# A change to a kernel

A Trainium2 kernel in raw Bass. Each change is traced through the code before it is run; then its result is given, and at the end why.

## The inputs

The reference program's inputs, by name, type and shape:

~~~text
x: float32 [12500, 64]
src: int32 [212500]
dst: int32 [212500]
edge_attr_32: float32 [212500, 32]
edge_type_200: int32 [212500]
L0_gnn_r: float32 [200, 64]
L0_gnn_W: float32 [64, 64]
L1_gnn_W1: float32 [64, 160]
L1_gnn_b1: float32 [64]
L1_gnn_W2: float32 [64, 64]
L1_gnn_b2: float32 [64]
L1_gnn_w_ih: float32 [192, 64]
L1_gnn_w_hh: float32 [192, 64]
L1_gnn_b_ih: float32 [192]
L1_gnn_b_hh: float32 [192]
L2_gnn_W1: float32 [64, 128]
L2_gnn_b1: float32 [128]
L2_gnn_W2: float32 [128, 64]
L2_gnn_b2: float32 [64]
L2_gnn_eps: float32 [1]
L3_gnn_W_l: float32 [64, 64]
L3_gnn_b_l: float32 [64]
L3_gnn_W_r: float32 [64, 64]
~~~

## The kernel

This version passes the check below. Parts that the changes do not touch are left out, as marked.

~~~python
from contextlib import ExitStack
import concourse.bass as bass
from concourse import mybir
ALU = mybir.AluOpType
ACT = mybir.ActivationFunctionType
AX_X = mybir.AxisListType.X
F32 = mybir.dt.float32
BF16 = mybir.dt.bfloat16
I32 = mybir.dt.int32
P = 128
N_NODES = 12500
N_EDGES = 212500
# ... lines 13 to 15 left out
J = 104
# ... lines 17 to 19 left out
GROUPS = J // JG
# ... lines 21 to 23 left out
ST = K * P
SUPERS = -(-N_EDGES // ST)
SUPERS += SUPERS % 2
HALF = SUPERS // 2
TILES = SUPERS * K
EP = TILES * P
# ... lines 30 to 42 left out
PACK = 2 * P
W = 80
ENDS = W + EDGE_F + 1
BASE_MAX = NP - P
EPS = 1e-5
RING = 4
TURNS = SUPERS // RING
LANDED = 16 * K
LAST_TILES = -(-N_EDGES // P) - (SUPERS - 1) * K
WORD = 4
GPS = 8
DSTEP = WORD * GPS
# ... lines 55 to 61 stand in the diff
PIECES = 8
PIECE_ENDS = (0, 12, 24, 36, 48, 60, 72, 85, JU)
HP = 13
RD = 4
UNITS_A = BLOCKS - 1
TURNS_A = 2 * UNITS_A
FIRST_A = TURNS - TURNS_A
TURNS_R = 1
FIRST_STEP = (FIRST_A - TURNS_R) * RING
JQ = 4
assert ENDS <= P and W % 16 == 0 and all((y * (1024 // (W // 16) + 1)) >> 10 == 16 * y // W for y in range(NP // 16))
# ... lines 73 to 79 stand in the diff
    if not (isinstance(value, int) and value <= 0):
        eng.wait_ge(sem, value)
# ... lines 82 to 92 left out
def gnn_kernel(nc, x_in, src_steps, src_rows, dst_rows, src_cols, dst_cols, edge_t, w0bd, w1ab, w1c, w2x, wihx, whx,
               w21, b21, w22, b22, eps_in, wl3, wr3b, out):
    with ExitStack() as ctx:
        def sb(c, name, shape, dt=F32):
            return c.enter_context(nc.sbuf_tensor(name, shape, dt))
        def psum(c, name, shape, dt=F32):
            return c.enter_context(nc.psum_tensor(name, shape, dt))
        def lasting_sem(name):
            return ctx.enter_context(nc.semaphore(name))
        stage_sems = []
        def sem(name):
            stage_sems.append(nc.alloc_semaphore(name=name))
            return stage_sems[-1]
# ... lines 106 to 109 left out
        u_tab = nc.dram_tensor("u_tab", [NP, F], F32).ap()
        dinv_tab = nc.dram_tensor("dinv_tab", [J, P], F32).ap()
        a_tab = nc.dram_tensor("a_tab", [NP, F], F32).ap()
        b_tab = nc.dram_tensor("b_tab", [NP, F], F32).ap()
        h2_tab = nc.dram_tensor("h2_tab", [NP, F], F32).ap()
        h3_tab = nc.dram_tensor("h3_tab", [NP, F], F32).ap()
# ... lines 116 to 123 stand in the diff
            return tab[0:NP, :].rearrange("(j p) f -> p j f", p=P)
        x_nm = sb(ctx, "x_nm", [P, J, F])
# ... lines 126 to 135 left out
        ident = sb(ctx, "ident", [P, P])
# ... lines 137 to 154 left out
        def hold(eng, semaphore, value):
            if not (isinstance(value, int) and value <= 0):
                eng.wait_ge(semaphore, value)
                eng.sem_inc(passed, 1)
# ... lines 159 to 167 left out
        class Norm:
# ... lines 169 to 178 left out
            def center(self, dve, c):
                st, cc = self.st, self.chunks[c]
                width = cc.stop - cc.start
# ... lines 182 to 185 left out
            def variance(self, dve, c):
                st, cc = self.st, self.chunks[c]
                dve.wait_ge(squared, self.chunks_before + c + 1)
                width = cc.stop - cc.start
                self.small(dve, dve.tensor_reduce(st[:, 2, cc], self.sq[:, c % 2, 0:width, :], AX_X, ALU.add))
                dve.tensor_scalar(st[:, 3, cc], st[:, 2, cc], 1.0 / F, EPS, ALU.mult, ALU.add).then_inc(var_ready, 1)
            def rescale(self, dve, c):
                st, cc = self.st, self.chunks[c]
                width = cc.stop - cc.start
                dve.wait_ge(rooted, self.chunks_before + c + 1)
                self.small(dve, dve.reciprocal(st[:, 1, cc], st[:, 4, cc]))
                dve.scalar_tensor_tensor(out=h_nm[:, cc, :], in0=h_nm[:, cc, :], scalar=0.0,
                                         in1=st[:, 1, cc, None].to_broadcast([P, width, F]), op0=ALU.max,
                                         op1=ALU.mult).then_inc(normed, 1)
            def square(self, act, c):
                cc = self.chunks[c]
# ... lines 202 to 206 left out
            def root(self, act, c):
                cc = self.chunks[c]
                act.wait_ge(var_ready, self.chunks_before + c + 1)
                nc.scalar.activation(self.st[:, 4, cc], self.st[:, 3, cc], ACT.Sqrt).then_inc(rooted, 1)
            def store(self, sp, table):
                for c, cc in enumerate(self.chunks):
                    sp.wait_ge(normed, self.chunks_before + c + 1)
                    sp.dma_start(by_node(table)[:, cc, :], h_nm[:, cc, :]).then_inc(table_stored, 16)
# ... lines 215 to 220 left out
        with ExitStack() as ph:
# ... lines 222 to 226 left out
            ends = (32, 64, 92, J)
# ... lines 228 to 237 left out
            one_lo = sb(ph, "one_lo", [P, 2, K, P, 2], BF16)
# ... lines 239 to 281 left out
            with nc.Block() as block:
                @block.sync
                def _(sp):
# ... lines 285 to 295 left out
                    for c, end in enumerate(ends):
                        cc = slice(ends[c - 1] if c else 0, end)
# ... lines 298 to 368 left out
                def _(dve):
                    n = 0
                    def step(ins):
                        nonlocal n
                        n += 1
                        ins.then_inc(prep, 1)
# ... lines 375 to 451 left out
                    for c in range(2):
                        half = slice(c * HALF, (c + 1) * HALF)
# ... lines 454 to 547 left out
        with ExitStack() as ph:
# ... lines 549 to 558 left out
            one_lo = sb(ph, "one_lo0", [P, 2, K, P], BF16)
# ... lines 560 to 582 left out
            with nc.Block() as block:
                @block.sync
                def _(sp):
# ... lines 586 to 589 left out
                    def load_windows(r, s):
                        base, more = window_parts_of(s, sp)
# ... lines 592 to 596 left out
                    for i in first_loop_last(sp, TURNS):
                        for r in range(RING):
# ... lines 599 to 602 left out
                            base, more = window_parts_of(s, sp)
# ... lines 604 to 809 left out
                def _(pool):
                    for i in first_loop_last(pool, TURNS):
                        for r in range(RING):
                            s = RING * i + r
                            hold(pool, msg_copied, 2 * s + 2)
                            for k in range(tiles_of(s)):
                                if k % (K // 2) == 0:
                                    hold(pool, at_ready, 2 * s + k // (K // 2) + 1)
                                pool.indirect_dma_start(
                                    sorted_tab[:, :], bass.IndirectOffsetOnAxis(ap=row_at[:, r, k:k + 1], axis=0),
                                    msg[:, r, k, :], None).then_inc(sent[r], 16)
                    for r in range(RING):
                        pool.wait_ge(sent[r], LANDED * TURNS - 16 * (K - LAST_TILES) * (r == RING - 1))
        end_stage()
        early.close()
        with ExitStack() as ph:
# ... lines 826 to 841 left out
            ps_iota = psum(ph, "ps_iota0", [P, 4, P])
# ... lines 843 to 854 left out
            with nc.Block() as block:
                @block.sync
                def _(sp):
                    first_rows = sorted_tab.rearrange("(a s r) f -> a s (r f)", a=1, r=SPAN_ROWS)
                    sp.dma_start(heads[:, 0:SPANS, None], first_rows[:, :, F:ROW], allow_slow_non_contiguous=True).then_inc(heads_in, 16)
                    for i in first_then_loop(sp, SPAN_TURNS):
                        for r in range(RING):
                            s = RING * i + r
                            hold(sp, paired, s - RING + 1)
                            hold(sp, hot_ready[r % 2], 2 * i + r // 2 - 1)
                            hold(sp, sums_past, s - RING + 1)
                            sp.dma_start(landed_rows[:, r, :, :, :].rearrange("p g n f -> p (g n f)"),
                                         sorted_tab[bass.ds(s * SPAN_ROWS, SPAN_ROWS), :]
                                         .rearrange("(p n) f -> p (n f)", p=P)).then_inc(landed[r], 16)
                @block.gpsimd
                def _(pool):
                    for i in first_then_loop(pool, SPAN_TURNS):
                        for r in range(RING):
                            s = RING * i + r
                            b = r % 2
                            hold(pool, seg_main, s - 1)
                            hold(pool, seg_past, s - 1)
                            hold(pool, paired, s + 1)
                            pool.tensor_tensor(shares_of[:, b, :, :], pairs[:, b, :, 0, :], pairs[:, b, :, 1, :],
                                               ALU.add).then_inc(grouped, 1)
                @block.vector
                def _(dve):
# ... lines 882 to 885 left out
                    def accumulate(r, s):
                        b = r % 2
                        base, more = span_parts(s, dve)
# ... lines 889 to 909 left out
                    dve.tensor_copy(ps_iota[:, 0, :], iotab[:, :]).then_inc(iota_set, 1)
                    dve.memset(one_row[:, :], 1.0).then_inc(one_set, 1)
                    dve.memset(heads[:, SPANS:SPANS + 1], float(PAD_NODE)).then_inc(tail_set, 1)
# ... lines 913 to 916 left out
                    dve.tensor_tensor(more_r[:, 0, :], heads[:, 1:SPANS + 1], heads[:, 0:SPANS],
                                      ALU.subtract).then_inc(meta_step, 1)
# ... lines 919 to 923 left out
                    dve.scalar_tensor_tensor(out=span_meta[:, :], in0=heads[:, 0:SPANS], scalar=float(PACK2),
                                             in1=head_rows[:, 0, :], op0=ALU.mult, op1=ALU.add).then_inc(meta_step, 1)
# ... lines 926 to 928 left out
                    dve.tensor_tensor(more_r[:, 0, :], head_rows[:, 1, :], head_rows[:, 0, :],
                                      ALU.subtract).then_inc(meta_step, 1)
# ... lines 931 to 971 left out
                def _(pe):
# ... lines 973 to 977 left out
                    def further_products(b, s):
                        base, more = span_parts(s, pe)
# ... lines 980 to 985 left out
                        pe.sem_inc(seg_past, 1)
# ... lines 987 to 1005 left out
        meta_far = sb(ctx, "meta_far", [1, SUPERS], I32)
        cumx_far = sb(ctx, "cumx_far", [1, SUPERS], I32)
# ... lines 1008 to 1021 stand in the diff
            step_n = sb(ph, "step_n", [P, 3, TC])
            step_i = sb(ph, "step_i", [P, TC], I32)
            near = sb(ph, "near", [P, RING, ST], I32)
            near_below = sb(ph, "near_below", [P, 2, ST], BF16)
            start_f = sb(ph, "start_f", [P, TC])
            counts = sb(ph, "counts", [P, THRESHOLDS])
            ends = sb(ph, "plan_ends", [P, 2])
# ... lines 1029 to 1044 stand in the diff
                def _(sp):
                    sp.dma_start(dst_i, dst_rows.rearrange("(c p) e -> p c e", c=2)).then_inc(edges_in, 16)
                    sp.dma_start(src_i, src_rows.rearrange("c p e -> p c e")).then_inc(edges_in, 16)
                    sp.wait_ge(rec_ready, 1)
# ... lines 1049 to 1059 stand in the diff
                              channel_multiplier=WORD * THRESHOLDS).then_inc(limits, 1)
                    pool.wait_ge(near_at, 1)
                    for c in range(TC):
                        if c >= RING:
                            pool.wait_ge(near_counted, c - RING + 1)
# ... lines 1065 to 1072 stand in the diff
                                         stop=True)
                    last.then_inc(ends_turned, 1)
                    pe.wait_ge(flag_ready, 1)
                    pe.matmul(ps_flag[:, 0:2], ones[:, :], flags[:, 4:6], start=True, stop=True).then_inc(flag_spread, 1)
                @block.vector
                def _(dve):
                    n = 0
                    def step(ins):
                        nonlocal n
                        n += 1
                        ins.then_inc(plan, 1)
# ... lines 1084 to 1111 left out
                    dve.sem_inc(rec_ready, 1)
                    for c in range(TC):
                        dve.wait_ge(near_in[c % RING], 16 * (c // RING + 1))
                        dve.tensor_scalar(near_below[:, c % 2, :], near[:, c % RING, :], limit[:, c:c + 1], None,
                                          ALU.is_lt).then_inc(near_counted, 1)
                        dve.wait_ge(near_counted, c + 1)
                        step(dve.tensor_reduce(step_n[:, 2, c:c + 1], near_below[:, c % 2, :], AX_X, ALU.add))
                    settled()
# ... lines 1120 to 1135 stand in the diff
                    settled()
                    for c in range(2):
                        step(dve.tensor_tensor(flags[:, 4 + c:5 + c], flags[:, 1:2], flags[:, 2:3], ALU.mult))
                    settled()
                    dve.sem_inc(flag_ready, 1)
                    step(dve.tensor_scalar(turns_r[:, :], flags[:, 4:6], float(TURNS_R - FIRST_A), float(FIRST_A), ALU.mult,
                                           ALU.add))
                    dve.wait_ge(flag_spread, 1)
# ... lines 1144 to 1163 left out
                    step(dve.scalar_tensor_tensor(out=meta_far[:, :], in0=base_far[0:1, :], scalar=float(PACK),
                                                  in1=rows[:, 2, :], op0=ALU.mult, op1=ALU.add))
                    A, S = FIRST_A * RING, SUPERS
                    step(dve.tensor_tensor_scan(rows[:, 3, A:S], rows[:, 2, A:S], rows[:, 2, A:S], 0.0, ALU.add,
                                                ALU.bypass))
                    settled()
                    step(dve.tensor_tensor_scan(rows[:, 3, 0:A], rows[:, 2, 0:A], rows[:, 2, 0:A], rows[:, 3, S - 1:S],
# ... lines 1171 to 1178 stand in the diff
            LAG = 13
            ends = (7, 15, 22, GROUPS)
            norm = Norm(ph, 1, smalls_before=0 * CHUNKS, bounds=[0] + [e * JG for e in ends])
# ... lines 1182 to 1184 left out
            ps_out = psum(ph, "ps_out", [P, AB, 8, F])
            ps_ht = psum(ph, "ps_ht", [P, AB, 4, P])
            ps_ab = psum(ph, "ps_ab", [P, AB, 2, 4 * F])
# ... lines 1188 to 1193 left out
            with nc.Block() as block:
                @block.sync
                def _(sp):
                    load_first_indices(sp, 1, 0)
                    for g in range(GROUPS):
                        sp.wait_ge(ab_copied, g + 1)
                        for end, tab in enumerate((a_tab, b_tab)):
                            rows_of = tab[g * GN:(g + 1) * GN, :].rearrange("(j p) f -> p j f", p=P)
                            sp.dma_start(rows_of, ab[:, g % 3, end, :, :]).then_inc(ab_out[g % 3], 16)
                    for b in range(3):
                        sp.wait_ge(ab_out[b], 32 * len(range(b, GROUPS, 3)))
                @block.gpsimd
                def _(pool):
                    for g in range(GROUPS):
                        cols = slice(g * JG, (g + 1) * JG)
                        pool.wait_ge(upd_ready, g + 1)
                        pool.tensor_tensor(x_nm[:, cols, :], x_nm[:, cols, :], upd[:, g % 3, :, :],
                                           ALU.add).then_inc(x_updated, 1)
                @block.vector
                def _(dve):
                    for g in range(GROUPS):
# ... lines 1215 to 1217 left out
                        dve.tensor_tensor(upd[:, g % 3, :, :], ps_out[:, g % AB, 0:JG, :],
                                          dinv[:, g * JG:(g + 1) * JG, None].to_broadcast([P, JG, F]),
                                          ALU.mult).then_inc(upd_ready, 1)
# ... lines 1221 to 1267 left out
                def _(act):
                    def keep_h(g):
# ... lines 1270 to 1272 left out
                        nc.scalar.activation(h_t[:, g % AB, :, :], ps_ht[:, g % AB, 0:2, :],
                                             ACT.Copy).then_inc(turned_copied, 1)
                    def keep_ends(g):
# ... lines 1276 to 1278 left out
                        nc.scalar.activation(ab[:, g % 3, :, :, :].rearrange("p e (q c) f -> p q e (c f)", c=2),
                                             ps_ab[:, g % AB, :, :].rearrange("p q (e m) -> p q e m", e=2),
                                             ACT.Copy).then_inc(ab_copied, 1)
# ... lines 1282 to 1295 left out
        def gather_rows(pool, table, dest, landed, used):
            for i in first_loop_last(pool, TURNS):
                for r in range(RING):
# ... lines 1299 to 1301 left out
                    for k in range(tiles_of(s)):
                        pool.indirect_dma_start(
                            dest[:, r, k, :], None, table[:, :],
                            bass.IndirectOffsetOnAxis(ap=idx[:, r, k:k + 1], axis=0)).then_inc(landed[r], 16)
        end_stage()
        with ExitStack() as ph:
# ... lines 1308 to 1315 left out
            hot = sb(ph, "hot1", [P, 2, K, W])
            act_rows = sb(ph, "act_rows", [P, 2, K, F + 1])
# ... lines 1318 to 1329 stand in the diff
            ps_seg = psum(ph, "ps_seg1", [P, 4, P])
            ps_iota = psum(ph, "ps_iota1", [P, 4, P])
# ... lines 1332 to 1340 stand in the diff
            relx_ready, dstx_spread, hotx_ready, prex_done, segx_hot, segx_done = (
                sem(f"l1_{n}") for n in ("relx_ready", "dstx_spread", "hotx_ready", "prex_done", "segx_hot", "segx_done"))
            pre_main, pre_done, pre_added, act_ready, seg_main, acc_done = (
                sem(f"l1_{n}") for n in ("pre_main", "pre_done", "pre_added", "act_ready", "seg_main", "acc_done"))
            with nc.Block() as block:
                @block.sync
                def _(sp):
                    for i in first_then_loop(sp, TURNS):
                        for r in range(RING):
                            s = RING * i + r
                            base, more = window_parts_of(s, sp)
                            if not isinstance(i, int):
                                hold(sp, landed[r], LANDED * i)
                                sp.dma_start(idx[:, r, :], src_steps[bass.ds(s, 1), :, :].rearrange("s p k -> p (s k)")
                                             ).then_inc(idx_in[1][r], 16)
# ... lines 1356 to 1366 stand in the diff
                                    hold(sp, pre_main, s + 1)
                                    hold(sp, prex_done, seen + w + 1)
                                    sp.dma_start(ends_w[0:W, r, :],
                                                 b_tab[bass.ds(further(sp, base, w), W), :]).then_inc(win_x, 16)
                                    hold(sp, win_x, (seen + w + 1) * 16)
# ... lines 1372 to 1379 stand in the diff
                    def one_hots(b, offsets):
# ... lines 1381 to 1393 stand in the diff
                    def relate(b, s):
                        need(dve, dst_spread, s - 1)
                        need(dve, hot_ready, s - 1)
                        dve.tensor_scalar(rel[:, b, :], dstf[:, bass.ds(s * K, K)], base_all[:, bass.ds(s, 1)], -1.0,
                                          ALU.subtract, ALU.max).then_inc(rel_f, 1)
                        dve.wait_ge(rel_f, s + 1)
                        dve.tensor_scalar(relb[:, b, :], rel[:, b, :], float(P), None, ALU.min).then_inc(rel_ready, 1)
                    def accumulate(b, s, base):
                        cols = acc_t[0:F + 1, bass.ds(base, W)]
# ... lines 1403 to 1422 stand in the diff
                        with dve.If(more > 0):
# ... lines 1424 to 1427 left out
                            with dve.Fori(0, more) as w:
                                hold(dve, segx_done, seen + w + 1)
                                dve.tensor_scalar(relx[:, :], relx[:, :], -float(W), None, ALU.add)
# ... lines 1431 to 1437 left out
                    for i in first_loop_last(dve, TURNS):
                        for r in range(RING):
# ... lines 1440 to 1444 left out
                            dve.tensor_scalar(ends_of[0:W, r, :, :], ps_dst[0:W, :, :], pidx[0:W, 0:1], None,
                                              ALU.is_equal).then_inc(hot_t_ready, 1)
# ... lines 1447 to 1454 stand in the diff
                                if not (isinstance(s, int) and s == 0):
                                    further_sums(1 - b, s - 1)
                                own_more = dve.value_load(meta[0:1, bass.ds(s, 1)], min_val=0,
                                                          max_val=BASE_MAX * PACK + PACK - 1) % PACK
                                with dve.If(own_more > 0):
# ... lines 1460 to 1462 left out
                                    with dve.Fori(0, own_more) as w:
                                        hold(dve, dstx_spread, seen + w + 1)
                                        dve.tensor_scalar(relx[:, :], relx[:, :], -float(W), None, ALU.add)
                                        dve.drain()
                                        dve.tensor_scalar(relxb[:, :], relx[:, :], -1.0, float(P), ALU.max,
# ... lines 1468 to 1471 left out
                                        dve.tensor_scalar(ends_of[0:W, r, :, :], ps_dst[0:W, :, :], pidx[0:W, 0:1], None,
                                                          ALU.is_equal).then_inc(hotx_ready, 1)
# ... lines 1474 to 1480 stand in the diff
                            dve.tensor_tensor(pre[:, b, :, :], ps_pre[:, b, :, :], a_rows[:, r, :, :],
                                              ALU.add).then_inc(pre_added, 1)
                    base, more = window_parts_of(SUPERS - 1, dve)
                    accumulate(1, SUPERS - 1, base)
                    further_sums(1, SUPERS - 1)
                @block.tensor
                def _(pe):
# ... lines 1488 to 1502 left out
                    def further_sums(b, s):
                        base, more = window_parts_of(s, pe)
# ... lines 1505 to 1512 left out
                    def groups(b, s, low, high):
                        for k in range(low, high):
# ... lines 1515 to 1519 left out
                            pe.matmul(ps_adj[:, k % 2, 0:KEYS], one_lo[:, b, k, :], one_key[:, b, k, :], start=True,
                                      stop=True).then_inc(adj_done, 1)
                    pe.wait_ge(edge_w_in, 16 * RING)
                    for started in (dstx_spread, prex_done, segx_done):
                        pe.sem_inc(started, 1)
# ... lines 1525 to 1611 left out
        with ExitStack() as ph:
            GBUF = 3
            HBUF = 2
            ends = (8, 16, 23, GROUPS)
# ... lines 1616 to 1632 left out
                def _(sp):
                    load_first_indices(sp, 2, FIRST_A * RING)
                    sp.dma_start(cnt_tab.rearrange("(a j) p -> a (j p)", a=1), acc_t[F:F + 1, :]).then_inc(cnt_out, 16)
                    sp.wait_ge(cnt_out, 16)
                    sp.dma_start(cnt_j[:, :], cnt_tab).then_inc(cnt_back, 16)
                    sp.wait_ge(cnt_back, 16)
                    norm.store(sp, h2_tab)
# ... lines 1640 to 1703 left out
                def _(pool):
                    for g in range(GROUPS):
                        cols = slice(g * JG, (g + 1) * JG)
                        b = g % GBUF
                        pool.wait_ge(n_ready, g + 1)
                        if g >= GBUF:
                            pool.wait_ge(x_done, g - GBUF + 1)
                        pool.tensor_tensor(mix[:, b, :, :], h_nm[:, cols, :], new[:, b, :, :], ALU.subtract).then_inc(d1, 1)
                        pool.wait_ge(d1, g + 1)
                        pool.tensor_tensor(mix[:, b, :, :], mix[:, b, :, :], rz[:, b, :, F:2 * F], ALU.mult).then_inc(d2, 1)
                        pool.wait_ge(d2, g + 1)
                        pool.tensor_tensor(mix[:, b, :, :], mix[:, b, :, :], new[:, b, :, :], ALU.add).then_inc(d3, 1)
# ... lines 1716 to 1753 left out
        def edge_sums(layer, table):
            with ExitStack() as ph:
# ... lines 1756 to 1765 left out
                ps_iota = psum(ph, f"ps_iota{layer}", [P, 4, P])
# ... lines 1767 to 1806 left out
                with nc.Block() as block:
                    @block.sync
                    def _(sp):
                        sp.dma_start(by_node(x_tab), x_nm[:, :, :]).then_inc(x_saved, 16)
                        def load_indices(r, t, s):
                            hold(sp, landed[r], LANDED * t)
                            sp.dma_start(idx[:, r, :], src_steps[bass.ds(s, 1), :, :].rearrange("s p k -> p (s k)")
                                         ).then_inc(idx_in[layer][r], 16)
                        with sp.Fori(1, TURNS_A) as i:
                            for r in range(RING):
                                load_indices(r, i, FIRST_A * RING + RING * i + r)
                        for i, steps in rest(sp):
                            for r in range(RING):
                                load_indices(r, TURNS_A + i, steps[r])
# ... lines 1821 to 1837 left out
                    def _(dve):
# ... lines 1839 to 1862 left out
                        def accumulate(q, s, b):
                            base, more = far_parts(s, dve)
# ... lines 1865 to 1981 left out
                    def _(pe):
# ... lines 1983 to 2011 left out
                        def products(q, s, r, t, b):
                            word = pe.value_load(meta_far[0:1, bass.ds(s, 1)], min_val=0,
                                                 max_val=BASE_MAX * PACK + PACK - 1)
# ... lines 2015 to 2054 left out
        with ExitStack() as ph:
            HB = 3
            ends = (8, 16, 23, GROUPS)
# ... lines 2058 to 2084 left out
                def _(act):
                    for g in range(GROUPS):
                        act.wait_ge(hid_done, g + 1)
                        if g >= HB:
                            act.wait_ge(out_ready, g - HB + 1)
                        nc.scalar.activation(hid[:, g % HB, :], ps_hid[:, g % HB, :], ACT.Relu,
                                             bias=b21_sb[:, 0:1]).then_inc(hid_ready, 1)
                        for c, end in enumerate(ends[:-1]):
                            if g == end + 2:
                                norm.square(act, c)
                            if g == end + 4:
                                norm.root(act, c)
                    norm.square(act, CHUNKS - 1)
                    norm.root(act, CHUNKS - 2)
                    norm.root(act, CHUNKS - 1)
# ... lines 2100 to 2120 left out
                def _(sp):
                    load_first_indices(sp, 3, FIRST_A * RING)
                    norm.store(sp, h3_tab)
# ... lines 2124 to 2126 left out
        with ExitStack() as ph:
            GB = 8
            NG = J // GB
            LIN = 3
            ends = (4, 8, 11, NG)
# ... lines 2132 to 2135 left out
            with nc.Block() as block:
                @block.tensor
                def _(pe):
                    for g in range(NG):
                        if g >= 4:
                            pe.wait_ge(meaned, g - 3)
                        for q in range(GB):
                            j = g * GB + q
                            last = pe.matmul(ps_l[:, g % 4, q, :], acc_t[:, j * P:(j + 1) * P], wl3_sb[:, :],
                                             start=True, stop=True)
                        last.then_inc(l_done, 1)
# ... lines 2147 to 2164 left out
                def _(pool):
                    for g in range(NG):
                        cols = slice(g * GB, (g + 1) * GB)
                        pool.wait_ge(meaned, g + 1)
                        pool.tensor_tensor(lin[:, g % LIN, :, :], lin[:, g % LIN, :, :], h_nm[:, cols, :],
                                           ALU.add).then_inc(summed, 1)
                @block.sync
                def _(sp):
                    first = 0
                    for end in ends:
                        cc = slice(first * GB, end * GB)
                        sp.wait_ge(x_done, end)
                        sp.dma_start(by_node(out)[:, cc, :], x_nm[:, cc, :]).then_inc(stored, 16)
                        first = end
                    sp.wait_ge(stored, 16 * len(ends))
# ... lines 2180 to 2246 left out
~~~

## The check

Each version is built for the chip and then run in the instruction-level simulator with its race detector on. The run must end, and the outputs must be finite and agree with the reference within bounds. A version can fail by a data race, a semaphore race, a deadlock, NaN or inf, wrong values, a read of memory that it has not written, or a refusal by the build. The simulator fills memory that was never written with NaN and refuses most reads of bytes that still belong to an earlier tile.

## Change 1, to the kernel above

~~~diff
--- before.py
+++ after.py
@@ -55,7 +55,11 @@
 KEYS = JU * WORD
 CODE = 512
 DENSE = SUPERS * DSTEP
-THRESHOLDS = DENSE // WORD // P
+NODE_GROUPS = DENSE // WORD
+THRESHOLDS = -(-NODE_GROUPS // P)
+BATCH = 4
+BATCHES = -(-THRESHOLDS // BATCH)
+END_ROW, END_COL = divmod(NODE_GROUPS, THRESHOLDS) if NODE_GROUPS < P * THRESHOLDS else (P - 1, THRESHOLDS)
 DCOLS = 512
 DCHUNKS = DCOLS // DSTEP
 BLOCKS = DENSE // DCOLS
@@ -73,7 +77,7 @@
 assert SORTED_ROWS % (FILLS * P) == 0 and FILL_ROWS * ROW <= NP - 3 * ST and SUPERS * F == NP and SORTED_ROWS < 1 << 24
 assert SPAN_GROUPS * SPANS * SHARE >= EP + (SHARE - 1) * JU * P and JU * P <= NP
 assert SUPERS % RING == 0 and SPANS % RING == 0 and 0 < LAST_TILES <= K
-assert KEYS <= CODE and THRESHOLDS * P * WORD == DENSE and BLOCKS * DCOLS == DENSE and FIRST_A * RING <= P
+assert KEYS <= CODE and END_ROW < P and BLOCKS * DCOLS == DENSE and GPS % 2 == 0 and FIRST_A * RING <= P
 assert 2 * PIECES == 4 * RING and TURNS_A * JQ < JU <= (TURNS_A + 1) * JQ and (TURNS_A + 1) * JQ <= J
 assert GROUPS % 2 == 0 and J % CHUNKS == 0 and PAD_NODE + P <= NP <= PACK * W and HALF <= P
 def need(eng, sem, value):
@@ -116,8 +120,9 @@
         sorted_tab = nc.dram_tensor("sorted_tab", [SORTED_ROWS, ROW], F32).ap()
         lo_tab = nc.dram_tensor("lo_tab", [SUPERS + 1, ST], BF16).ap()
         cnt_tab = nc.dram_tensor("cnt_tab", [J, P], F32).ap()
-        rec_tab = nc.dram_tensor("rec_tab", [EP, 2], F32).ap()
-        starts_tab = nc.dram_tensor("starts_tab", [P, THRESHOLDS], F32).ap()
+        rec_dram = nc.dram_tensor("rec_tab", [EP, 2], F32)
+        rec_tab = rec_dram.ap()
+        rec_runs = bass.AP(rec_dram, 0, [[2, EP - P + 1], [1, 2 * P]])
         x_tab = nc.dram_tensor("x_tab", [NP, F], F32).ap()
         adj_tab = nc.dram_tensor("adj_tab", [SUPERS, P, JU * DSTEP], BF16).ap()
         def by_node(tab):
@@ -1008,14 +1013,17 @@
         is_dense = sb(ctx, "is_dense", [P, 2])
         turns_r = sb(ctx, "turns_r", [1, 2], I32)
         until_dense = ExitStack()
-        starts = sb(until_dense, "starts", [1, P * THRESHOLDS], I32)
+        key_all = sb(until_dense, "key_all", [P, P, THRESHOLDS])
+        lo_all = sb(until_dense, "lo_all", [P, P, THRESHOLDS], BF16)
         with ExitStack() as ph:
             TC = THRESHOLDS + 1
             edges = h_nm[0:HALF, :, :].rearrange("p j f -> p (j f)").bitcast(I32)
             src_i, dst_i, part_i = (edges[:, n * 2 * ST:(n + 1) * 2 * ST].rearrange("p (c e) -> p c e", c=2)
                                     for n in range(3))
             low_i = sb(ph, "low_i", [HALF, 2, ST], I32)
-            rec = sb(ph, "rec_rows", [HALF, 2, ST, 2])
+            rec_run = sb(ph, "rec_run", [P, max(4 * ST, THRESHOLDS * 2 * P)])
+            rec = rec_run[0:HALF, 0:4 * ST].rearrange("p (c e a) -> p c e a", c=2, a=2)
+            run = rec_run[:, 0:THRESHOLDS * 2 * P].rearrange("p (c e a) -> p c e a", e=P, a=2)
             limit_i = sb(ph, "limit_i", [P, TC], I32)
             limit = sb(ph, "limit", [P, TC])
             below = sb(ph, "below", [P, TC, SUPERS])
@@ -1029,16 +1037,21 @@
             flags = sb(ph, "flags", [1, 8])
             ones = sb(ph, "plan_ones", [1, P])
             first_dense = sb(ph, "first_dense", [P, 2])
-            start_row = sb(ph, "start_row", [1, P * THRESHOLDS])
+            start_i = sb(ph, "start_i", [P, THRESHOLDS], I32)
+            run_part = sb(ph, "run_part", [P, 2, 2, BATCH, P])
             rows = sb(ph, "plan_rows", [1, 8, SUPERS])
-            rows_int = sb(ph, "plan_rows_int", [1, 6, SUPERS], I32)
+            rows_int = below[0:1, 0:6, :].bitcast(I32)
             ps_ends = psum(ph, "ps_ends", [P, 512])
             ps_flag = psum(ph, "ps_flag", [P, 512])
+            ps_run = psum(ph, "ps_run", [P, 2, 2, BATCH, P])
             edges_in, rec_ready, rec_out, limits, near_at, near_counted, plan = (
                 sem(f"p_{n}") for n in ("edges_in", "rec_ready", "rec_out", "limits", "near_at", "near_counted", "plan"))
-            starts_ready, starts_out, starts_in, ends_ready, ends_turned, flag_ready, flag_spread = (
-                sem(f"p_{n}") for n in ("starts_ready", "starts_out", "starts_in", "ends_ready", "ends_turned",
-                                        "flag_ready", "flag_spread"))
+            starts_ready, ends_ready, ends_turned, flag_ready, flag_spread = (
+                sem(f"p_{n}") for n in ("starts_ready", "ends_ready", "ends_turned", "flag_ready", "flag_spread"))
+            keys_split, lo_split, run_turned, keys_kept, lo_kept = (
+                sem(f"p_{n}") for n in ("keys_split", "lo_split", "run_turned", "keys_kept", "lo_kept"))
+            run_in = [sem(f"p_run_in{n}") for n in range(BATCHES)]
+            batches = [slice(n * BATCH, min(n * BATCH + BATCH, THRESHOLDS)) for n in range(BATCHES)]
             near_in = [sem(f"p_near_in{b}") for b in range(RING)]
             with nc.Block() as block:
                 @block.sync
@@ -1049,11 +1062,6 @@
                     by_row = rec_tab.rearrange("(c p e) a -> c p (e a)", c=2, p=HALF)
                     for c in range(2):
                         sp.dma_start(by_row[c], rec[:, c, :, :].rearrange("p e a -> p (e a)")).then_inc(rec_out, 16)
-                    sp.wait_ge(starts_ready, 1)
-                    sp.dma_start(starts_tab, start_f[:, 0:THRESHOLDS]).then_inc(starts_out, 16)
-                    sp.wait_ge(starts_out, 16)
-                    sp.dma_start(start_row[:, :], starts_tab.rearrange("(a p) t -> a (p t)", a=1)).then_inc(starts_in, 16)
-                    sp.wait_ge(rec_out, 32)
                 @block.gpsimd
                 def _(pool):
                     pool.iota(limit_i[:, :], [[WORD, TC]], base=0,
@@ -1065,8 +1073,43 @@
                         pool.indirect_dma_start(near[:, c % RING, :], None, dst_rows[:, :],
                                                 bass.IndirectOffsetOnAxis(ap=step_i[:, c:c + 1], axis=0)
                                                 ).then_inc(near_in[c % RING], 16)
+                    pool.wait_ge(rec_out, 32)
+                    pool.wait_ge(starts_ready, 1)
+                    for c in range(THRESHOLDS):
+                        pool.indirect_dma_start(run[:, c, :, :].rearrange("p e a -> p (e a)"), None, rec_runs,
+                                                bass.IndirectOffsetOnAxis(ap=start_i[:, c:c + 1], axis=0)
+                                                ).then_inc(run_in[c // BATCH], 16)
+                @block.scalar
+                def _(act):
+                    for n, cc in enumerate(batches):
+                        width = cc.stop - cc.start
+                        act.wait_ge(run_in[n], 16 * width)
+                        if n >= 2:
+                            act.wait_ge(run_turned, n - 1)
+                        nc.scalar.activation(run_part[:, n % 2, 1, 0:width, :], run[:, cc, :, 1], ACT.Copy).then_inc(lo_split, 1)
+                        if n >= 1:
+                            cc = batches[n - 1]
+                            act.wait_ge(run_turned, n)
+                            nc.scalar.activation(lo_all[:, :, cc].rearrange("e p c -> e c p"),
+                                                 ps_run[:, (n - 1) % 2, 1, 0:cc.stop - cc.start, :],
+                                                 ACT.Copy).then_inc(lo_kept, 1)
+                    cc = batches[-1]
+                    act.wait_ge(run_turned, BATCHES)
+                    nc.scalar.activation(lo_all[:, :, cc].rearrange("e p c -> e c p"),
+                                         ps_run[:, (BATCHES - 1) % 2, 1, 0:cc.stop - cc.start, :],
+                                         ACT.Copy).then_inc(lo_kept, 1)
                 @block.tensor
                 def _(pe):
+                    for n, cc in enumerate(batches):
+                        pe.wait_ge(keys_split, n + 1)
+                        pe.wait_ge(lo_split, n + 1)
+                        if n >= 2:
+                            pe.wait_ge(keys_kept, n - 1)
+                            pe.wait_ge(lo_kept, n - 1)
+                        for a in range(2):
+                            for c in range(cc.stop - cc.start):
+                                last = pe.transpose(ps_run[:, n % 2, a, c, :], run_part[:, n % 2, a, c, :], ident[:, :])
+                        last.then_inc(run_turned, 1)
                     pe.wait_ge(ends_ready, 1)
                     for c in range(2):
                         last = pe.matmul(ps_ends[0:1, c * P:(c + 1) * P], ends[:, c:c + 1], ident[:, :], start=True,
@@ -1120,16 +1163,33 @@
                     step(dve.scalar_tensor_tensor(out=start_f[:, :], in0=step_n[:, 1, :], scalar=float(ST),
                                                   in1=step_n[:, 2, :], op0=ALU.mult, op1=ALU.add))
                     settled()
-                    dve.sem_inc(starts_ready, 1)
+                    dve.tensor_copy(start_i[:, :], start_f[:, 0:THRESHOLDS]).then_inc(starts_ready, 1)
                     step(dve.tensor_tensor(counts[:, :], start_f[:, 1:TC], start_f[:, 0:THRESHOLDS], ALU.subtract))
-                    step(dve.tensor_copy(ends[:, 1:2], start_f[:, THRESHOLDS:TC]))
+                    step(dve.tensor_copy(ends[:, 1:2], start_f[:, END_COL:END_COL + 1]))
                     settled()
                     step(dve.tensor_reduce(ends[:, 0:1], counts[:, :], AX_X, ALU.max))
                     settled()
                     dve.sem_inc(ends_ready, 1)
+                    def keep_keys(n):
+                        cc = batches[n]
+                        dve.wait_ge(run_turned, n + 1)
+                        dve.tensor_copy(key_all[:, :, cc].rearrange("e p c -> e c p"),
+                                        ps_run[:, n % 2, 0, 0:cc.stop - cc.start, :]).then_inc(keys_kept, 1)
+                    for n, cc in enumerate(batches):
+                        width = cc.stop - cc.start
+                        dve.wait_ge(run_in[n], 16 * width)
+                        if n >= 2:
+                            dve.wait_ge(run_turned, n - 1)
+                        dve.scalar_tensor_tensor(out=run_part[:, n % 2, 0, 0:width, :],
+                                                 in0=limit[:, cc, None].to_broadcast([P, width, P]),
+                                                 scalar=-float(CODE // WORD), in1=run[:, cc, :, 0], op0=ALU.mult,
+                                                 op1=ALU.add).then_inc(keys_split, 1)
+                        if n >= 1:
+                            keep_keys(n - 1)
+                    keep_keys(BATCHES - 1)
                     dve.wait_ge(ends_turned, 1)
                     step(dve.tensor_reduce(flags[:, 0:1], ps_ends[0:1, 0:P], AX_X, ALU.max))
-                    step(dve.tensor_scalar(flags[:, 2:3], ps_ends[0:1, 2 * P - 1:2 * P], float(FIRST_STEP * ST), None,
+                    step(dve.tensor_scalar(flags[:, 2:3], ps_ends[0:1, P + END_ROW:P + END_ROW + 1], float(FIRST_STEP * ST), None,
                                            ALU.is_ge))
                     settled()
                     step(dve.tensor_scalar(flags[:, 1:2], flags[:, 0:1], float(P), None, ALU.is_le))
@@ -1171,8 +1231,6 @@
                                                 ALU.add, ALU.bypass))
                     settled()
                     step(dve.tensor_tensor(cumx_far[:, :], rows[:, 3, :], rows[:, 2, :], ALU.subtract))
-                    dve.wait_ge(starts_in, 16)
-                    step(dve.tensor_copy(starts[:, :], start_row[:, :]))
         end_stage()
         with ExitStack() as ph:
             AB = 2
@@ -1318,12 +1376,8 @@
             ps_dst = psum(ph, "ps_dst1", [P, K, P])
             ps_pre = psum(ph, "ps_pre", [P, 2, K, F])
             keys_i = sb(ph, "keys_i", [P, KEYS], I32)
-            steps_i = sb(ph, "steps_i", [P, SUPERS], I32)
-            group_i = sb(ph, "group_i", [P, GPS], I32)
-            step_code = sb(ph, "step_code", [P, SUPERS])
-            group_code = sb(ph, "group_code", [P, GPS])
-            rec = sb(ph, "rec", [P, RING, GPS, 2])
-            key_of = sb(ph, "key_of", [P, 2, GPS])
+            keys = key_all[:, :, :].rearrange("e p c -> e (p c)")
+            lows = lo_all[:, :, :].rearrange("e p c -> e (p c)")
             one_lo = sb(ph, "one_lo1", [P, 2, GPS, P], BF16)
             one_key = sb(ph, "one_key", [P, 2, GPS, KEYS], BF16)
             adj = sb(ph, "adj", [P, 2, JU, DSTEP], BF16)
@@ -1332,9 +1386,9 @@
             ps_adj = psum(ph, "ps_adj", [P, 2, 4 * P])
             win_in, edge_in, landed = ([sem(f"l1_{n}{r}") for r in range(RING)] for n in ("win_in", "edge_in", "landed"))
             edge_w_in = sem("l1_edge_w_in")
-            rec_in, adj_out = [sem(f"l1_rec_in{r}") for r in range(RING)], [sem(f"l1_adj_out{b}") for b in range(2)]
-            counters, codes_set, keyed, lo_hot, key_hot, adj_done, adj_kept = (
-                sem(f"l1_{n}") for n in ("counters", "codes_set", "keyed", "lo_hot", "key_hot", "adj_done", "adj_kept"))
+            adj_out = [sem(f"l1_adj_out{b}") for b in range(2)]
+            counters, lo_hot, key_hot, adj_done, adj_kept = (
+                sem(f"l1_{n}") for n in ("counters", "lo_hot", "key_hot", "adj_done", "adj_kept"))
             iota_set, cleared, ones_ready, win_x, rel_f, rel_ready, dst_spread, hot_t_ready, hot_ready = (
                 sem(f"l1_{n}") for n in ("iota_set", "cleared", "ones_ready", "win_x", "rel_f", "rel_ready", "dst_spread",
                                          "hot_t_ready", "hot_ready"))
@@ -1356,11 +1410,6 @@
                             hold(sp, pre_done, s - RING + 1)
                             sp.dma_start(ends_of[W:ENDS, r, :, :].rearrange("p k e -> p (k e)"), edge_t[:, bass.ds(s * ST, ST)]).then_inc(edge_in[r], 16)
                             sp.dma_start(ends_w[0:W, r, :], b_tab[bass.ds(base, W), :]).then_inc(win_in[r], 16)
-                            hold(sp, lo_hot, s - RING + 1)
-                            hold(sp, keyed, s - RING + 1)
-                            for k in range(GPS):
-                                at = sp.value_load(starts[0:1, bass.ds(s * GPS + k, 1)], min_val=0, max_val=N_EDGES)
-                                sp.dma_start(rec[:, r, k, :], rec_tab[bass.ds(at, P), :]).then_inc(rec_in[r], 16)
                             with sp.If(more > 0):
                                 seen = before(sp, s)
                                 with sp.Fori(0, more) as w:
@@ -1372,8 +1421,6 @@
                 @block.gpsimd
                 def _(pool):
                     pool.iota(keys_i[:, :], [[1, KEYS]], base=0, channel_multiplier=0).then_inc(counters, 1)
-                    pool.iota(steps_i[:, :], [[CODE * GPS, SUPERS]], base=0, channel_multiplier=0).then_inc(counters, 1)
-                    pool.iota(group_i[:, :], [[CODE, GPS]], base=0, channel_multiplier=0).then_inc(counters, 1)
                     gather_rows(pool, a_tab, a_rows, landed, pre_added)
                 @block.vector
                 def _(dve):
@@ -1381,13 +1428,10 @@
                         return dve.tensor_tensor(hot[:, b, :, :], ps_iota[:, 0:1, 0:W].to_broadcast([P, K, W]),
                                                  offsets[:, :, None].to_broadcast([P, K, W]), ALU.is_equal)
                     key_row = ps_iota[:, :, :].rearrange("p a b -> p (a b)")[:, None, 0:KEYS]
-                    dve.wait_ge(counters, 3)
+                    dve.wait_ge(counters, 1)
                     dve.tensor_copy(key_row[:, 0, :], keys_i[:, :]).then_inc(iota_set, 1)
-                    dve.tensor_copy(step_code[:, :], steps_i[:, :]).then_inc(codes_set, 1)
-                    dve.tensor_copy(group_code[:, :], group_i[:, :]).then_inc(codes_set, 1)
                     dve.memset(acc_t[0:F, :], 0.0).then_inc(cleared, 1)
                     dve.memset(acc_t[F:F + 2, :], 1.0).then_inc(cleared, 1)
-                    dve.wait_ge(codes_set, 2)
                     dve.memset(act_rows[:, :, :, :], 1.0).then_inc(ones_ready, 1)
                     dve.wait_ge(iota_set, 1)
                     dve.wait_ge(cleared, 2)
@@ -1403,20 +1447,16 @@
                         need(dve, acc_done, s)
                         dve.wait_ge(seg_main, s + 1)
                         dve.tensor_tensor(cols, cols, ps_seg[0:F + 1, 0, 0:W], ALU.add).then_inc(acc_done, 1)
-                    def group_keys(i, r):
-                        s, b = RING * i + r, r % 2
-                        dve.wait_ge(rec_in[r], 16 * GPS * i + 16 * GPS)
+                    def group_rows(s, r):
                         hold(dve, adj_done, GPS * (s - 1))
-                        dve.scalar_tensor_tensor(out=key_of[:, b, :], in0=rec[:, r, :, 0],
-                                                 scalar=step_code[:, bass.ds(s, 1)], in1=group_code[:, :],
-                                                 op0=ALU.subtract, op1=ALU.subtract).then_inc(keyed, 1)
-                        dve.tensor_tensor(one_lo[:, b, :, :], ps_iota[:, 0:1, :].to_broadcast([P, GPS, P]),
-                                          rec[:, r, :, 1:2].to_broadcast([P, GPS, P]), ALU.is_equal).then_inc(lo_hot, 1)
-                        dve.wait_ge(keyed, s + 1)
-                    def group_columns(i, r, h):
-                        b, half = r % 2, slice(h * (GPS // 2), (h + 1) * (GPS // 2))
-                        dve.tensor_tensor(one_key[:, b, half, :], key_row.to_broadcast([P, GPS // 2, KEYS]),
-                                          key_of[:, b, half, None].to_broadcast([P, GPS // 2, KEYS]),
+                        dve.tensor_tensor(one_lo[:, r % 2, :, :], ps_iota[:, 0:1, :].to_broadcast([P, GPS, P]),
+                                          lows[:, bass.ds(s * GPS, GPS), None].to_broadcast([P, GPS, P]),
+                                          ALU.is_equal).then_inc(lo_hot, 1)
+                    def group_columns(s, r, h):
+                        half = GPS // 2
+                        dve.tensor_tensor(one_key[:, r % 2, h * half:h * half + half, :],
+                                          key_row.to_broadcast([P, half, KEYS]),
+                                          keys[:, bass.ds(s * GPS + h * half, half), None].to_broadcast([P, half, KEYS]),
                                           ALU.is_equal).then_inc(key_hot, 1)
                     def further_sums(b, s):
                         base, more = window_parts_of(s, dve)
@@ -1447,8 +1487,8 @@
                             need(dve, pre_done, s)
                             dve.wait_ge(rel_f, s + 1)
                             one_hots(b, rel[:, b, :]).then_inc(hot_ready, 1)
-                            group_keys(i, r)
-                            group_columns(i, r, 0)
+                            group_rows(s, r)
+                            group_columns(s, r, 0)
                             if not (isinstance(s, int) and s == 0):
                                 accumulate(1 - b, s - 1, last_base)
                             with dve.If(more > 0):
@@ -1474,7 +1514,7 @@
                                         dve.drain()
                                 dve.drain()
                             relate(1 - b, s + 1)
-                            group_columns(i, r, 1)
+                            group_columns(s, r, 1)
                             need(dve, act_ready, s - 1)
                             hold(dve, pre_done, s + 1)
                             dve.wait_ge(landed[r], LANDED * i + 16 * tiles_of(s))
~~~

### Trace

1. Hunks in order.
   - Constants: `THRESHOLDS` by ceiling, plus `BATCH`, `BATCHES`, `END_ROW`, `END_COL`; an assert is changed.
   - DRAM: `starts_tab` is removed, and `rec_runs` is an overlapping view of `rec_tab`.
   - Plan SBUF: `starts` gives way to `key_all` and `lo_all`; `rec` and `run` share `rec_run`; `start_row` gives way to `start_i` and `run_part`; `rows_int` lies on `below`.
   - Plan PSUM and semaphores: `ps_run`, `keys_split`, `lo_split`, `run_turned`, `keys_kept`, `lo_kept`, `run_in`.
   - Plan engines: SP loses the starts round trip, Pool gathers 13 runs, ACT and DVE split and keep, PE transposes.
   - Layer 1: the record loads, `keyed`, `codes_set` and two iotas go; `group_rows` and `group_columns` read `lows` and `keys`.

2. Numbers. `SUPERS * F == NP` with NP = 104·128 = 13312 fits F = 64, SUPERS = 208, ST = 1024, K = 8 and EP = 212992. `KEYS` is 392 if JU is 98. DENSE = 208·32 = 6656, NODE_GROUPS = 1664, THRESHOLDS = 13, TC = 14. Batches are 4, 4, 4, 1. Since 1664 < 1664 is false, END_ROW, END_COL = 127, 13. Then `start_f[:, 13:14]` and column 255 of `ps_ends` are the old operands.

3. Does the gather overwrite `rec` before it is stored? `rec` holds 4·1024 words on 104 partitions; `run` holds 13·256 = 3328 words on 128, in the same bytes. Both stores add 16 to `rec_out`, and Pool has `pool.wait_ge(rec_out, 32)`, which is all the increments there are. The Trainium skill on DMA says that only the full count means all data has landed; here it also covers the DRAM write that the gather reads. SP's removed wait on `rec_out` has therefore moved to Pool, its user. DVE's writes of `rec` precede `rec_ready`, hence the stores.

4. Index order and bounds. `start_i` is written by `dve.tensor_copy(...).then_inc(starts_ready, 1)` after `settled()`, and Pool waits for 1. The largest dense threshold is 4·(127·13+12) = 6652, and the view has EP−P+1 = 212865 rows, each 256 words. A start no larger than 212864 stays inside, and padding lies after the real nodes, so starts for thresholds at most 6652 stay lower if the rows are sorted by destination, as this counting plan needs. All of `rec_tab` is stored: 104·2·1024 = 212992 rows.

   One thing remains: `[[2, EP - P + 1], [1, 2 * P]]` has row step 2 and row length 256. A builder that takes the index multiplier from the step gives record starts; one that takes it from the row length would not. The Trainium skill does not say, so this is residual risk rather than a finding.

5. Batch pipeline.
   - n=0: DVE waits `run_in[0] >= 64` (four DMAs), writes slot 0 half 0; ACT writes slot 0 half 1. PE waits both splits at 1, does eight transposes, and `run_turned` becomes 1.
   - n=1: slot 1, after which DVE and ACT keep batch 0 at `run_turned >= 1`.
   - n=2: before writing slot 0 again, both engines wait `run_turned >= 1`; PE waits `keys_kept >= 1` and `lo_kept >= 1` before overwriting PSUM slot 0.
   - n=3: width 1, `run_in[3] >= 16`, `run_turned >= 2`, kept counts >= 2; the final keeps wait `run_turned >= 4`.

   The increment sits on the last transpose. The skill's TensorE page says matmuls complete in program order, which covers the other seven. Each `run_in[n]` is awaited at its total, so no partial count is met.

6. PSUM. `ps_run` is 16·128·4 = 8192 bytes, four banks; each `[n%2, a]` is exactly 2 KiB. With `ps_ends` and `ps_flag` six of eight banks are used. DVE reads a=0, ACT reads a=1, PE writes the other slot: three engines on disjoint banks. Every transpose output is fp32 from fp32 input, within one bank, and nothing accumulates. Can a later transpose's bit clearing damage the earlier columns? The PSUM page says only bits are cleared, not data.

7. Cycle? DVE increments `ends_ready` before its key loop; PE reaches its `ends_ready` wait after all batches; DVE waits `ends_turned` after its own loop. Pool's gather needs `starts_ready` from before the loop. No circle.

8. Arithmetic and layout. `limit[p,c]` is 4(13p+c)=4g, so `-float(CODE // WORD)` gives −512g. The old key was code − 512·8·s − 512·k with g = 8s+k; equal. Transposition takes `run_part[p, c, e]` to `ps_run[e, c, p]`, written to `key_all[e, p, c]`; flattening gives column 13p+c = g. `lows` uses the same order. The integers are below 2^24 in fp32, and bf16 holds 0 to 127 exactly; larger values cannot round into that range.

9. Operand rules. The split has two SBUF inputs at partition 0. The keeps read PSUM and write SBUF, the bf16 output included. Layer 1 compares one PSUM operand (`ps_iota`) with one SBUF operand, within the limit of one PSUM tensor input. Copy on ACT is ordinary.

10. `rows_int` on `below`: 6·208 words on partition 0, inside 14·208. `below` serves the counting; the row arithmetic comes after `ends_turned`. The lines that touch them, 1084 to 1111 and 1144 to 1163, are left out.

11. Layer 1. `lo_hot` still gets one increment per step and `key_hot` two, as PE was fed before. One counter iota remains and DVE waits for 1. `group_rows` holds `adj_done` at 8(s−1) before reusing slot s%2: at s=2 it waits for 8, all of step 0; at s=207, 1648, through step 205. `group_columns` follows it on the same queue. The removed `keyed` wait guarded only `key_of`, and SP's two removed holds only `rec`. The keys were written in an earlier block, and `until_dense` keeps them alive as it kept `starts`.

12. Space. Plan stage: key_all+lo_all−starts = +3328, run_part+start_i = +8244, start_row+rows_int = −11648; net −76 bytes. Layer 1 gains 3328 and drops 832+832+32+32+256+64 = 2048; net +1280. The stage between gains 3328. The totals cannot be formed from the printed lines.

13. Weighing. No race, starvation or wrong index follows from the printed lines. The riskiest access is the gather into `run` over `rec`, closed by `pool.wait_ge(rec_out, 32)`; what stays open is the builder's multiplier for the overlapping view and the unformed space totals. The forecast is a pass.

Verdict before the run: it passes the check (chance of passing: 77 in 100).

### Result

The version was refused by the build.

~~~text
AssertionError: indirect_dma_start: the indexed AP [[2, 212865], [1, 256]] (in_ when in_offset is given, out when out_offset is given) must be contiguous. The chip reads each indexed row at base + index * (product of the sizes after the offset axis) and ignores the AP's strides. Index a contiguous view instead, for example flatten the tensor and multiply the indices by the real row stride.
  line 2284, in kernel: gnn_kernel(nc, **aps)
  line 1065, in gnn_kernel: @block.gpsimd
  line 1079, in _: pool.indirect_dma_start(run[:, c, :, :].rearrange("p e a -> p (e a)"), None, rec_runs,
~~~

## Trying a fix

Step 4 named this risk: the view's row step is 2 and its row length 256. The message settles it: `rec_runs`, `[[2, 212865], [1, 256]]`, is refused because the chip multiplies the index by the product of the sizes after axis 0, 256, and not by 2. A repair that keeps the indices in `start_i` needs a contiguous view with multiplier 2; `rec_tab` is that.

~~~diff
--- before.py
+++ after.py
@@ -121,7 +121,5 @@
         lo_tab = nc.dram_tensor("lo_tab", [SUPERS + 1, ST], BF16).ap()
         cnt_tab = nc.dram_tensor("cnt_tab", [J, P], F32).ap()
-        rec_dram = nc.dram_tensor("rec_tab", [EP, 2], F32)
-        rec_tab = rec_dram.ap()
-        rec_runs = bass.AP(rec_dram, 0, [[2, EP - P + 1], [1, 2 * P]])
+        rec_tab = nc.dram_tensor("rec_tab", [EP, 2], F32).ap()
         x_tab = nc.dram_tensor("x_tab", [NP, F], F32).ap()
         adj_tab = nc.dram_tensor("adj_tab", [SUPERS, P, JU * DSTEP], BF16).ap()
@@ -1077,5 +1075,5 @@
                     pool.wait_ge(starts_ready, 1)
                     for c in range(THRESHOLDS):
-                        pool.indirect_dma_start(run[:, c, :, :].rearrange("p e a -> p (e a)"), None, rec_runs,
+                        pool.indirect_dma_start(run[:, c, :, :].rearrange("p e a -> p (e a)"), None, rec_tab[:, :],
                                                 bass.IndirectOffsetOnAxis(ap=start_i[:, c:c + 1], axis=0)
                                                 ).then_inc(run_in[c // BATCH], 16)
~~~

`rec_tab` is contiguous and has 2 words after axis 0, so index `start_i` addresses its record at word 2 * start, and 256 words from there are the 128 records wanted. The new risk is that the run length must come from the destination, since the indexed row has 2 words; a builder that demands equal row lengths would refuse it. The space totals of the later stages and the reuse of `below` were never reached either. The message's advice to flatten favours the patch. Chance of passing: 66 in 100.

The patched version failed with a data race.

~~~text
RaceCondition: Single-core race (core 0)
READ(flags) without proper synchronization with prior op WRITE(flags) which is DVE instruction #4596, but this READ is only synchronized with DVE instructions through #4593.
Prior Instruction I-8709 : DVE TensorReduce wait:S[p_ends_turned]>=1 out=[dt.float32@flags_set:[[8, 1], [1, 1]]] in=[dt.float32@ps_ends_set:[[512, 1], [1, 128]]] op=AluOpType.max axis=AxisListType.X  update:S[p_plan]++1
Current Instruction I-8712 : DVE TensorScalarPtr wait:S[p_plan]>=5 out=[dt.float32@flags_set+1:[[8, 1], [1, 1]]] in=[dt.float32@flags_set:[[8, 1], [1, 1]], 128] op0=AluOpType.is_le reverse0=False op1=AluOpType.bypass reverse1=False apply_transpose=False is_tensor_scalar_addr=False is_scalar_tensor_tensor=False is_tensor_tensor_scan=False negate_second_output=False  update:S[p_plan]++1
~~~

### A second try, on top of the first

The refused view is gone and the run now gets past the gather, so the first cause holds; a second fault that it hid shows. The DVE function counts its steps in `n`, through `nonlocal n` in `step`. Change 1 adds `for n, cc in enumerate(batches):` in that same function, which rebinds the counter and leaves it at 3. The reduce into `flags[:, 0:1]` then makes it 4 and the `is_ge` step 5. The wait before the `is_le` step is therefore `p_plan>=5`, a count that the `TC` reduces of the near loop alone, 14 steps, had long passed. Nothing orders that read after the write of `flags`. The repair must leave the counter alone, so the loop needs a name of its own. `keep_keys(n)` has its own parameter, and the printed ACT and PE loops feed no such counter.

~~~diff
--- before.py
+++ after.py
@@ -1174,15 +1174,15 @@
                         dve.tensor_copy(key_all[:, :, cc].rearrange("e p c -> e c p"),
                                         ps_run[:, n % 2, 0, 0:cc.stop - cc.start, :]).then_inc(keys_kept, 1)
-                    for n, cc in enumerate(batches):
+                    for batch, cc in enumerate(batches):
                         width = cc.stop - cc.start
-                        dve.wait_ge(run_in[n], 16 * width)
-                        if n >= 2:
-                            dve.wait_ge(run_turned, n - 1)
-                        dve.scalar_tensor_tensor(out=run_part[:, n % 2, 0, 0:width, :],
+                        dve.wait_ge(run_in[batch], 16 * width)
+                        if batch >= 2:
+                            dve.wait_ge(run_turned, batch - 1)
+                        dve.scalar_tensor_tensor(out=run_part[:, batch % 2, 0, 0:width, :],
                                                  in0=limit[:, cc, None].to_broadcast([P, width, P]),
                                                  scalar=-float(CODE // WORD), in1=run[:, cc, :, 0], op0=ALU.mult,
                                                  op1=ALU.add).then_inc(keys_split, 1)
-                        if n >= 1:
-                            keep_keys(n - 1)
+                        if batch >= 1:
+                            keep_keys(batch - 1)
                     keep_keys(BATCHES - 1)
                     dve.wait_ge(ends_turned, 1)
~~~

With `batch` as the loop name, the two `flags` steps continue the old count and each later settling waits for every earlier step again. The batch waits keep their values, so the pipeline is unchanged. What remains open lies behind this point: `rows_int` on the bytes of `below`, the layer 1 reads of `keys` and `lows`, and whether the gathered runs hold the right values. The build has passed, so space is no longer a risk. Chance of passing: 84 in 100.

The patched version passed the check.

The pass confirms both parts together: the gather indexed through `rec_tab[:, :]`, with 256 words a partition taken from the destination, and the DVE counter left intact under the name `batch`. The run of the first patch had already reached past the gather and the key loop. The patch cures both faults and gives up no overlap and no part of the change. It was not run on a chip, and the printed lines show no other place to mend.

## Why change 1 failed

Two rules decide the case. The first comes from the message of the build: an indexed row starts at the index times the product of the sizes after the offset axis, and strides are ignored. Under `rec_runs` index 1 would have meant word 256, where record 1 starts at word 2. Before the change the records were read by plain DMAs from `rec_tab[bass.ds(at, P), :]`, so no hand-built view was indexed there.

The second is a rule of Python: a loop variable that bears the name of a counter in the same function rebinds that counter, also where an inner function changes it through `nonlocal`. The near loop of the version before the change runs over `c`, which left the counter `n` alone.

On a chip. The build refuses this version, so no program exists and nothing reaches a chip.

The trace in hindsight. Step 4 reached the right operand. It noted that a builder taking the multiplier from the row length "would not" give record starts, then filed this as "residual risk rather than a finding". The view's row step, 2, differs from its row length, 256, and that mismatch was on the page.

Steps 5 and 7 ran the DVE batch loop without looking at its variable. `for n, cc in enumerate(batches)` stands in the function that sets `n = 0` and whose `step` does `nonlocal n` and `n += 1`, all of it printed. The body of `settled()` is not printed, but the run showed its effect: a wait on `p_plan` for a count met long before, and a race on `flags`. Step 13's "No race" was therefore false. Its denial of a wrong index was false too, since by the message's rule `rec_runs` would have been read at the wrong words.

To carry over. When an indirect DMA indexes a hand-built view, check that the view is contiguous, so that its row step equals the product of the sizes after the indexed axis; here they were 2 and 256. When a loop is added to a function with a `nonlocal` counter, check that the loop variable does not reuse its name.
